# A change to a kernel

A Trainium2 kernel in raw Bass. Each change is traced through the code before it is run; then its result is given, and at the end why.

## The inputs

From the reference program:

~~~python
kernel_name = 'mk_gnn_resnorm_d2_gnn_r32_e9f945'
~~~

The reference program's inputs, by name, type and shape:

~~~text
x: float32 [3125, 128]
src: int32 [100000]
dst: int32 [100000]
edge_attr_16: float32 [100000, 16]
edge_weight: float32 [100000]
node_vec1: float32 [3125, 1]
L0_gnn_w_enc: float32 [128, 128]
L0_gnn_b_enc: float32 [128]
L0_gnn_g_enc: float32 [128]
L0_gnn_be_enc: float32 [128]
L0_gnn_w_time: float32 [32, 1]
L0_gnn_b_time: float32 [32]
L0_gnn_g_time: float32 [32]
L0_gnn_be_time: float32 [32]
L0_gnn_wm: float32 [2, 160, 320]
L0_gnn_bm: float32 [2, 160]
L0_gnn_gm: float32 [2, 160]
L0_gnn_bem: float32 [2, 160]
L0_gnn_wu: float32 [2, 160, 320]
L0_gnn_bu: float32 [2, 160]
L0_gnn_gu: float32 [2, 160]
L0_gnn_beu: float32 [2, 160]
L0_gnn_wg: float32 [2, 1, 160]
L0_gnn_bg: float32 [2, 1]
L0_gnn_w_out: float32 [128, 160]
L0_gnn_b_out: float32 [128]
L1_gnn_Wl: float32 [3, 128, 128]
L1_gnn_bl: float32 [3, 128]
L1_gnn_Wr: float32 [3, 128, 128]
L1_gnn_br: float32 [3, 128]
L1_gnn_We: float32 [3, 16, 128]
L1_gnn_att_w: float32 [3, 4, 32]
L1_gnn_bias: float32 [3, 128]
L1_gnn_gamma: float32 [3, 128]
L1_gnn_beta: float32 [3, 128]
L1_gnn_Wf: float32 [128, 128]
L1_gnn_bf: float32 [128]
~~~

## The kernel

This version passes the check below. Parts that the changes do not touch are left out, as marked.

~~~python
from contextlib import ExitStack
import concourse.bass as bass
from concourse import mybir
F32 = mybir.dt.float32
BF16 = mybir.dt.bfloat16
I32 = mybir.dt.int32
ALU = mybir.AluOpType
ACT = mybir.ActivationFunctionType
AX = mybir.AxisListType
N = 3125
E = 100000
B = 112
NB = 28
NP = B * NB
LASTB = N - (NB - 1) * B
C = 782
LASTC = E - 127 * C
T = 896
NQ = T // 4
ROWS = 128 * T
RW = 19
D = 160
# ... lines 23 to 28 stand in the diff
        self.own, self.last = own, (own, 0)
    def wait_ge(self, sem, value):
        if value > self.seen.get(sem.name, 0):
            self.eng.wait_ge(sem, value)
            self.seen[sem.name] = value
    def wait_own(self):
        self.wait_ge(*self.last)
    def done(self, inst, sem=None):
        sem = sem or self.own
        inst.then_inc(sem, 1)
        self.count[sem.name] = self.count.get(sem.name, 0) + 1
        self.last = (sem, self.count[sem.name])
        return self.last
def gnn_program(nc, a, out):
    with ExitStack() as ctx:
        def sb(name, shape, dt=F32):
            return ctx.enter_context(nc.sbuf_tensor(name, shape, dt))
        def sem(name):
            return ctx.enter_context(nc.semaphore(name))
# ... lines 48 to 53 stand in the diff
        W = sb("W", [128, T])
        BT = sb("BT", [1, NQ], I32)
        ident = sb("ident", [128, 128])
        identb = sb("identb", [128, 128], BF16)
        iota = sb("iota", [128, B])
        iotab = sb("iotab", [128, B], BF16)
        ones = sb("ones", [128, 128])
        rmask = sb("rmask", [B, 1])
# ... lines 62 to 67 stand in the diff
        def carve(n, parts=128):
            r = AR[0:parts, cur[0]:cur[0] + n]
            cur[0] += n
            assert cur[0] <= 48840, cur[0]
            return r
        X = carve(NB * 128, B).rearrange("p (b f) -> p b f", f=128)
# ... lines 74 to 80 left out
        sort_end = cur[0]
        HT1 = carve(3 * B).rearrange("p (g n) -> p g n", g=3)
        HT2 = carve(3 * B, 33).rearrange("p (g n) -> p g n", g=3)
# ... lines 84 to 104 left out
        ring0 = cur[0]
# ... lines 106 to 123 left out
        SSQ = carve(4 * 8).rearrange("p (g n) -> p g n", g=4)
# ... lines 125 to 130 left out
        one_row = ones[0:1, 0:B]
        k = [0]
# ... lines 133 to 171 stand in the diff
        SQ = tab_flat[0:B, 0:NB * D].rearrange("p (b f) -> p b f", f=D)
        SQ128 = SQ[:, :, 0:128]
# ... lines 174 to 199 left out
        def row(v1):
# ... lines 201 to 209 left out
        s_pool = sem("s_pool")
        s_ld = [sem(f"s_ld{i}") for i in range(4)]
        s_sc = [sem(f"s_sc{i}") for i in range(8)]
        s_w = [sem(f"s_w{i}") for i in range(14)]
        s_tab = sem("s_tab")
        s_rg = [sem(f"s_rg{i}") for i in range(4)]
        s_st = [sem(f"s_st{i}") for i in range(4)]
        s_nb = [sem(f"s_nb{i}") for i in range(4)]
        s_nl = [sem(f"s_nl{i}") for i in range(4)]
        s_g = [sem(f"s_g{i}") for i in range(32)]
        s_ste = [sem(f"s_ste{i}") for i in range(4)]
        s_r2 = sem("s_r2")
        s_o = sem("s_o")
        s_vown, s_sown, s_pown = sem("s_vown"), sem("s_sown"), sem("s_pown")
        s_dve, s_act, s_pe = sem("s_dve"), sem("s_act"), sem("s_pe")
        s_tp, s_ts, s_mm, s_aev, s_dev = (sem(n) for n in ("s_tp", "s_ts", "s_mm", "s_aev", "s_dev"))
# ... lines 226 to 238 stand in the diff
                    "ga0 init0 pad0 gedge0 ga1 sum0 var0 hc0_0 hc0_1 hc0_2 hc0_3 "
# ... lines 240 to 248 stand in the diff
            i = PH.index(p)
            return NB * sum(SETS[:i]) + b * SETS[i] + s + 1 if b >= 0 else 0
        def mm_at(p, b):
            return NB * PH.index(p) + b + 1 if b >= 0 else 0
# ... lines 253 to 263 left out
        def tile_at(layer, t):
            return layer * T + t + 1 if t >= 0 else 0
        def gath_at(layer, t):
# ... lines 267 to 272 stand in the diff
            if cache.get("g") != g8 and cache.get("h") != g8:
                cache["h"], cache["vh"] = cache.get("g"), cache.get("v")
                _, vs = nc.values_load_multi_w_load_instructions(
                    BT[0:1, g8 * 4:g8 * 4 + 4], engines=[ENG[name]], min_val=0, max_val=NB,
                    skip_runtime_bounds_check_because="a sum of NB comparisons, so 0 to NB")
                cache["g"], cache["v"] = g8, vs
            return (cache["v"] if cache["g"] == g8 else cache["vh"])[j % 4]
# ... lines 280 to 323 stand in the diff
                    w.wait_ge(s_dve, DV["tw0"])
                else:
                    w.wait_ge(s_tab, 32 + 32 * (layer - 1))
                for t in range(T):
                    g = layer * T + t
                    if layer < 2:
                        if t >= 32:
                            w.wait_ge(s_sum, quad_at(layer, t // 4 - 8))
                        e.indirect_dma_start(
                            out=XJ1[:, t % 32, :], out_offset=None, in_=tabs_d[0][:, :],
                            in_offset=bass.IndirectOffsetOnAxis(ap=SRC[:, t:t + 1], axis=0)).then_inc(s_g[g % 32], 16)
                    else:
                        if t >= 32:
                            w.wait_ge(s_px, quad_at(layer - 2, t // 4 - 8))
                        e.indirect_dma_start(
                            out=XJ2[:, t % 32, :], out_offset=None, in_=tabs_d[1][:, :],
                            in_offset=bass.IndirectOffsetOnAxis(ap=SRC[:, t:t + 1], axis=0)).then_inc(s_g[g % 32], 16)
        def sync_program(e):
# ... lines 342 to 361 stand in the diff
            load(0, WE, a["w_encT"])
            load(0, BE, row(a["b_enc"]))
            load(0, WT[0:1, :], row(a["w_timeT"]))
            load(0, WT[1:2, :], row(a["b_time"]))
# ... lines 366 to 369 left out
            for l in range(2):
                w.wait_ge(s_dve, DV["henc"] if l == 0 else DV["edge0"])
# ... lines 372 to 381 left out
                w.wait_ge(s_dve, DV["henc"] if l == 0 else DV["h0_3"])
# ... lines 383 to 390 left out
                load(i, WU1v[:, 0, D:161], a["wg"][l, 0:128].unsqueeze(1))
                load(i, WU2v[0:32, 0, D:161], a["wg"][l, 128:D].unsqueeze(1))
# ... lines 393 to 400 stand in the diff
                            if g8 == 0:
                                w.wait_ge(s_dve, DV["tw0"])
                            w.wait_ge(s_ea, 2 * g8 - 6)
                            e.dma_start(RG[:, g8 % 4, :, :].rearrange("p t w -> p (t w)"),
                                        recv[:, g8 * 8 * RW:(g8 + 1) * 8 * RW]).then_inc(s_rg[g8 % 4], 16)
# ... lines 406 to 409 left out
                else:
                    for g8 in range(T // 8 + 2):
                        if g8 < T // 8:
                            read_ste(e, w, 1, g8)
                        if g8 >= 2:
                            w.wait_ge(s_nbx, 2 * (g8 - 2) + 2)
                            n0 = 2 * (g8 - 2) % 8
                            e.dma_start(nbb_d[g8 - 2], NBB[:, n0:n0 + 2, :, :].rearrange("p g k n -> p (g k n)")).then_inc(
# ... lines 418 to 424 left out
            for l in range(3):
# ... lines 426 to 438 left out
                w.wait_ge(s_dve, DV[f"ga{l}"])
                e.dma_start(TABG[B:128, :, :], WEx.unsqueeze(1).to_broadcast([16, NB + 1, 132])).then_inc(s_tab, 16)
                w.wait_ge(s_dve, DV[f"pad{l}"])
                e.dma_start(tabs_d[1].rearrange("(b p) f -> p b f", p=B), Z132).then_inc(s_tab, 16)
                for g8 in range(T // 8):
                    read_ste(e, w, l + 2, g8)
                    if l == 0 and g8 == 0:
                        for k4 in range(4):
                            w.wait_ge(s_nb[k4], 16 * (T // 8 // 4))
                    w.wait_ge(s_dve, DV[f"pad{l}"])
# ... lines 449 to 451 left out
                    n0 = 2 * g8 % 8
                    e.dma_start(NBB[:, n0:n0 + 2, :, :].rearrange("p g k n -> p (g k n)"), nbb_d[g8]).then_inc(s_nl[g8 % 4], 16)
# ... lines 454 to 457 left out
            e.dma_start(out[0:(NB - 1) * B, :].rearrange("(b p) f -> p b f", p=B), X[:, 0:NB - 1, :]).then_inc(s_o, 16)
            e.dma_start(out[(NB - 1) * B:N, :], X[0:LASTB, NB - 1, :]).then_inc(s_o, 16)
            w.wait_ge(s_o, 32)
        def read_ste(e, w, layer, g8):
            if layer == 1 and g8 == 0:
                for k4 in range(4):
                    w.wait_ge(s_st[k4], 16 * (T // 8 // 4))
# ... lines 465 to 473 left out
            e.dma_start(STE[:, g8 % 4, :], ste_d[g8]).then_inc(s_ste[g8 % 4], 16)
        def scalar_program(e):
# ... lines 476 to 489 stand in the diff
                w.wait_ge(s_mm, mm_at(p, b - 3))
                i = e.activation(ring1[:, r, :], PS[bank][:, 0:B], ACT.Copy)
                if two:
                    i = e.activation(ring2[0:32, r, :], PS[bank][0:32, 128:128 + B], ACT.Copy)
                done(i, s_ts)
            def root(x, scale, name):
                w.wait_ge(s_dve, DV[name])
                w.wait_ge(s_dve, DV["eps"])
                return e.activation(x, x, ACT.Sqrt, bias=eps[0:x.shape[0], :], scale=scale)
            w.wait_ge(s_dve, DV["ht1"])
# ... lines 500 to 503 left out
            for l in range(2):
                for b in range(-1, NB):
                    if b + 1 < NB:
                        turn_block(f"tab{l}", b + 1, 0, (b + 1) % 2, HT1, HT2, True)
                    if b >= 0:
                        w.wait_ge(s_mm, mm_at(f"tab{l}", b))
                        w.wait_ge(s_dve, DV["henc"] if l == 0 else DV[f"h0_{b // CH}"])
                        done(e.activation(Z[:, b, 0:D], PS[2 + b % 4][0:B, 0:D], ACT.Copy), s_aev)
                for j in range(-2 if l == 0 else 0, NQ + 1):
# ... lines 513 to 525 left out
                    if 0 <= j < NQ:
# ... lines 527 to 529 left out
                        for kk in range(4):
                            t = 4 * j + kk
                            w.wait_own()
                            done(e.activation(JK, PS[(t // 2) % 4][:, (t % 2) * D:(t % 2 + 1) * D], ACT.Square,
                                              accum_out=SSQ[:, j % 4, kk:kk + 1]))
                        w.wait_own()
                        done(e.activation(SSQ[:, j % 4, 4:8], SSQ[:, j % 4, 0:4], ACT.Sqrt, bias=eps[:, :], scale=1.0 / D), s_rms)
                    if 1 <= j <= NQ:
                        i = j - 1
                        if l > 0:
                            g8 = i // 2
                            w.wait_ge(s_oh, quad_at(1, i))
                            w.wait_ge(s_dve, DV["big"])
# ... lines 543 to 580 left out
            for l in range(3):
# ... lines 582 to 584 left out
                for j in range(NQ + 7):
                    def mb(t):
                        i, kk = t // 4, t % 4
# ... lines 588 to 591 left out
                    def relu(u):
# ... lines 593 to 595 left out
                        w.wait_ge(s_dve, DV[f"ga{l}"])
# ... lines 597 to 636 left out
                    if 5 <= j <= NQ + 4:
                        i = j - 5
                        w.wait_ge(s_nl[(i // 2) % 4], 16 * (l * (T // 32) + i // 8 + 1))
# ... lines 640 to 642 left out
                w.wait_ge(s_pe, PM[f"var{l}"])
                done(e.activation(RL[0:B, 0, 0:128], PS[0][0:B, 0:128], ACT.Sqrt, bias=eps[0:B, :], scale=1.0 / N), s_act)
            for b in range(-1, NB):
# ... lines 646 to 651 left out
                done(e.activation(Z128[:, b, :], PS[2 + b % 4][0:B, 0:128], ACT.Copy), s_aev)
                if b % CH == CH - 1:
                    q, lo = b // CH, b + 1 - CH
                    done(root(ssq33[:, lo:lo + CH], 1.0 / 128, f"y{q}_0"), s_act)
# ... lines 656 to 672 stand in the diff
                    turn_block("enc", b + 1, 0, X, (b + 1) % 2, False)
                if b < 0:
# ... lines 675 to 677 left out
                w.wait_ge(s_dve, DV["wenc"])
# ... lines 679 to 682 left out
            for l in range(2):
                p = f"tab{l}"
                for b in range(-1, NB):
                    if b + 1 < NB:
                        w.wait_ge(s_dve, DV["henc"] if l == 0 else DV[f"h0_{(b + 1) // CH}"])
# ... lines 688 to 698 left out
                for j in range(-2 if l == 0 else 0, NQ + 2):
# ... lines 700 to 707 left out
                    if 0 <= j < NQ:
# ... lines 709 to 715 left out
                        w.wait_ge(s_dve, DV["bt"])
# ... lines 717 to 733 left out
                for b in range(-1, NB):
                    if b + 1 < NB:
                        turn_block(p, b + 1, 0, H, (b + 1) % 2, True)
                        w.wait_ge(s_dve, DV[f"m{l}_{(b + 1) // CH}"])
# ... lines 738 to 760 left out
            for l in range(3):
# ... lines 762 to 776 left out
                for j in range(NQ + 6):
# ... lines 778 to 791 left out
                    def spread(t):
                        i, kk, bk = t // 4, t % 4, 3 + t % 2
# ... lines 794 to 836 left out
                w.wait_ge(s_dve, DV[f"sum{l}"])
# ... lines 838 to 852 left out
        def vector_program(e):
            w = Turn(e, s_vown)
            done = w.done
            def v(inst):
                w.done(inst)
            def mile(inst, name):
                _, n = w.done(inst, s_dve)
                assert n == DV[name], (n, name)
# ... lines 861 to 867 left out
            def sumsq(z3, sq, ssq, name):
                v(e.tensor_tensor(sq, z3, z3, ALU.mult))
                w.wait_own()
                mile(e.tensor_reduce(ssq, sq, AX.X, ALU.add), name)
            def inverse(ssq, name):
                w.wait_ge(s_act, AC[name])
                v(e.reciprocal(ssq, ssq))
# ... lines 875 to 958 stand in the diff
            mile(e.memset(X[:, NB - 1, :], 0.0), "xinit")
            w.wait_ge(s_w[0], 16 * 11)
            mean_free(WE.unsqueeze(1), mud[:, 0:1], 128)
# ... lines 962 to 967 left out
            mile(e.tensor_tensor(WT, WT, mud[0:2, 0:1].to_broadcast([2, 32]), ALU.subtract), "wenc")
# ... lines 969 to 981 left out
            mile(e.tensor_scalar(H, H, 0.0, None, ALU.max), "henc")
            def residual_norm(lo, name, act):
                Xc, Zc, nc_ = X[:, lo:lo + CH, :], Z128[:, lo:lo + CH, :], n33[:, lo:lo + CH]
# ... lines 985 to 995 left out
            for l in range(2):
# ... lines 997 to 1082 left out
                for q, lo in enumerate(range(0, NB, CH)):
# ... lines 1084 to 1090 left out
                    w.wait_ge(s_act, AC[f"tw{l}_{q}"])
# ... lines 1092 to 1106 left out
            for q, lo in enumerate(range(0, NB, CH)):
                Zc, Sc, nc_ = Z128[:, lo:lo + CH, :], SQ128[:, lo:lo + CH, :], n33[:, lo:lo + CH]
# ... lines 1109 to 1113 left out
                w.wait_ge(s_act, AC[f"on{q}"])
# ... lines 1115 to 1138 left out
            for l in range(3):
# ... lines 1140 to 1143 left out
                mile(e.memset(MALL, BIG), f"init{l}")
                for b in range(NB):
                    w.wait_ge(s_mm, mm_at(p, b))
# ... lines 1147 to 1153 stand in the diff
                    if 5 <= j <= NQ + 4:
                        i = j - 5
                        w.wait_ge(s_gp, quad_at(l, i))
# ... lines 1157 to 1282 left out
        def _(e):
            gpsimd_program(e)
        @block.scalar
        def _(e):
            scalar_program(e)
        @block.tensor
        def _(e):
            tensor_program(e)
        @block.vector
        def _(e):
            vector_program(e)
        @block.sync
        def _(e):
# ... lines 1296 to 1327 left out
~~~

## The check

Each version is built for the chip and then run in the instruction-level simulator with its race detector on. The run must end, and the outputs must be finite and agree with the reference within bounds. A version can fail by a data race, a semaphore race, a deadlock, NaN or inf, wrong values, a read of memory that it has not written, or a refusal by the build. The simulator fills memory that was never written with NaN and refuses most reads of bytes that still belong to an earlier tile.

## Change 1, to the kernel above

~~~diff
--- before.py
+++ after.py
@@ -23,6 +23,20 @@
 BIG = -float(2 ** 100)
 LN_EPS = 1e-5
 CH = 7
+KD = 56
+PART = 132
+PARTS = [(q, q * PART, min((q + 1) * PART, C)) for q in (4, 5, 0, 1, 2, 3)]
+SEL = float(2 ** 20)
+def sort_groups():
+    return [(q, c, min(c + 4, hi)) for q, lo, hi in PARTS for c in range(lo, hi, 4)]
+SG = sort_groups()
+NSG = len(SG)
+NPAD = PARTS[0][2] - PARTS[0][1] + PARTS[1][2] - PARTS[1][1]
+ORDER = [c for _, lo, hi in SG for c in range(lo, hi)]
+TILES = [0]
+for _, lo, hi in SG:
+    TILES.append(TILES[-1] + hi - lo)
+LOADS = [(lo, min(lo + 16, hi)) for _, a, hi in PARTS for lo in range(a, hi, 16)]
 class Turn:
     def __init__(self, eng, own):
         self.eng, self.seen, self.count = eng, {}, {}
@@ -48,6 +62,7 @@
         rec_d = nc.dram_tensor("rec_d", (ROWS + 128, RW), F32).ap()
         ste_d = nc.dram_tensor("ste_d", (T // 8, 128, 1024), F32).ap()
         nbb_d = nc.dram_tensor("nbb_d", (T // 8, 128, 8 * B), BF16).ap()
+        key_d = nc.dram_tensor("key_d", (2, C, 128), BF16).ap()
         tabs_d = [nc.dram_tensor("ptab_d", (NP, D), F32).ap(), nc.dram_tensor("gtab_d", (NP, 132), F32).ap()]
         SRC = sb("SRC", [128, T], I32)
         DL = sb("DL", [128, T])
@@ -62,6 +77,7 @@
         padc = sb("padc", [B, 1])
         eps = sb("eps", [128, 1])
         bigc = sb("bigc", [128, 1])
+        mone = sb("mone", [128, 1])
         AR = sb("AR", [128, 48840])
         PS = [ctx.enter_context(nc.psum_tensor(f"PS{i}", [128, 512], F32)) for i in range(8)]
         cur = [0]
@@ -133,39 +149,46 @@
         def tmp(n, parts=128):
             r = AR[0:parts, k[0]:k[0] + n]
             k[0] += n
-            assert k[0] <= sort_end
+            assert k[0] <= ring0, (k[0], ring0)
             return r
-        EA = tmp(C * 16)
+        HC = C // 2
+        EA = tmp(HC * 16)
         REC = AR[:, ring0:ring0 + C * RW]
+        rowi = AR[:, ring0 + C * RW:ring0 + C * RW + C].bitcast(I32)
+        BC = AR[0:112, ring0 + C * (RW + 1):ring0 + C * (RW + 1) + 2048].bitcast(BF16).rearrange("p (g n) -> p g n", g=2)
+        e0 = ring0 + C * (RW + 1) + 2048
+        tio, tb = AR[0:1, e0:e0 + NQ], AR[0:1, e0 + NQ:e0 + 2 * NQ]
         dsti = tmp(C).bitcast(I32)
         srci = tmp(C).bitcast(I32)
         wraw = tmp(C)
         dstf = tmp(C)
-        pos = tmp(C)
-        bacc = tmp(C)
-        ga = tmp(C)
-        gb = tmp(C)
-        mk = tmp(C)
-        sc = tmp(C)
-        eidx = tmp(C)
-        rowi = AR[:, ring0 + C * RW:ring0 + C * RW + C].bitcast(I32)
-        onesC = tmp(C)
-        PADT = tmp(T // 16 * RW)
+        hii = tmp(C).bitcast(I32)
+        hib = tmp(C // 2).bitcast(BF16)
+        lob = tmp(C // 2).bitcast(BF16)
+        padadd = tmp(NPAD)
+        PADT = tmp(T // 32 * RW)
         LT = tmp(128)
-        CG = tmp(NB + 1)
-        CN = tmp(NB)
+        NEG = tmp(64).bitcast(BF16)
+        onesb = tmp(KD // 2).bitcast(BF16)
+        iop, iot = tmp(1), tmp(1)
+        HS = tmp(KD, KD)
+        SB = tmp(KD, KD)
+        TOT = tmp(KD)
+        OFF = tmp(KD)
+        CN, NT, TE, BS = tmp(NB), tmp(NB), tmp(NB), tmp(NB)
         NTi = tmp(NB).bitcast(I32)
-        NT = tmp(NB)
-        TE = tmp(NB)
-        OFF = tmp(NB)
-        BS = tmp(NB)
-        tio = tmp(NQ, 1)
-        tb = tmp(NQ, 1)
+        onesN = tmp(NB)
+        KT = AR[:, e0 + 2 * NQ:e0 + 2 * NQ + 256].bitcast(BF16).rearrange("p (g w n) -> p g w n", g=2, w=2)
+        RHS = tmp(3 * KD, 112).rearrange("p (g n) -> p g n", g=3)
+        OTR = tmp(3 * 512, 112).rearrange("p (g n) -> p g n", g=3)
+        EQR = tmp(2 * 256).bitcast(BF16).rearrange("p (g n) -> p g n", g=2)
+        OH = [tmp(112 * PART // 2).bitcast(BF16).rearrange("p (k c) -> p k c", k=112) for _ in range(2)]
+        POSF, POSG = tmp(16), tmp(16)
+        posi, lane, tile_ = tmp(16).bitcast(I32), tmp(16).bitcast(I32), tmp(16).bitcast(I32)
         RECv = REC.rearrange("p (c w) -> p c w", w=RW)
         RECi = REC.bitcast(I32).rearrange("p (c w) -> p c w", w=RW)
         PADv = PADT.rearrange("p (t w) -> p t w", w=RW)
         recv = rec_d[0:ROWS, :].rearrange("(p t) w -> p (t w)", p=128)
-        CUTS = ((0, 80), (80, 280), (280, C))
         REC2 = AR[:, ring0:ring0 + T * RW]
         R2 = REC2.rearrange("p (t w) -> p t w", w=RW)
         R2i = REC2.bitcast(I32).rearrange("p (t w) -> p t w", w=RW)
@@ -226,13 +249,17 @@
         s_sum, s_rms, s_ut, s_vt, s_wt, s_scat, s_acc = (
             sem(n) for n in ("s_sum", "s_rms", "s_ut", "s_vt", "s_wt", "s_scat", "s_acc"))
         s_oh, s_ea, s_turn, s_ste_ev, s_nbx = (sem(n) for n in ("s_oh", "s_ea", "s_turn", "s_ste_ev", "s_nbx"))
+        s_tr, s_tev, s_ot, s_gm, s_eq, s_cv, s_hs, s_xp, s_xr, s_row, s_koh, s_hp = (
+            sem(n) for n in ("s_tr", "s_tev", "s_ot", "s_gm", "s_eq", "s_cv", "s_hs", "s_xp", "s_xr", "s_row", "s_koh", "s_hp"))
+        s_key = [sem(f"s_key{i}") for i in range(2)]
+        s_bc = [sem(f"s_bc{i}") for i in range(2)]
         s_e, s_relu, s_att, s_lin, s_hi, s_spread, s_mb = (
             sem(n) for n in ("s_e", "s_relu", "s_att", "s_lin", "s_hi", "s_spread", "s_mb"))
         s_tree, s_mn, s_r1, s_gp, s_arg, s_p, s_px, s_oh2, s_scat2, s_acc2, s_stb = (
             sem(n) for n in ("s_tree", "s_mn", "s_r1", "s_gp", "s_arg", "s_p", "s_px", "s_oh2", "s_scat2", "s_acc2", "s_stb"))
         def places(names):
             return {n: i + 1 for i, n in enumerate(names.split())}
-        DV = places("eps big identb iotab ht1 padea cn bt row0 rec0 row1 rec1 row2 rec2 tinit xinit wenc sumsq0 sumsq1 henc "
+        DV = places("eps big identb padea keys neg dl hs sb iotab bt ht1 tinit xinit wenc sumsq0 sumsq1 henc "
                     "w0 wu0 tw0 edge0 m0_0 m0_1 m0_2 m0_3 us0_0 h0_0 us0_1 h0_1 us0_2 h0_2 us0_3 h0_3 "
                     "w1 wu1 edge1 m1_0 m1_1 m1_2 m1_3 us1_0 h1_0 us1_1 h1_1 us1_2 h1_2 us1_3 h1_3 "
                     "on0 x0_0 x0_1 on1 x1_0 x1_1 on2 x2_0 x2_1 on3 x3_0 x3_1 "
@@ -240,9 +267,10 @@
                     "init1 pad1 gedge1 ga2 sum1 var1 hc1_0 hc1_1 hc1_2 hc1_3 "
                     "init2 pad2 gedge2 sum2 var2 hc2_0 hc2_1 hc2_2 hc2_3 "
                     "y0_0 y0_1 y1_0 y1_1 y2_0 y2_1 y3_0 y3_1")
-        AC = places("ea rms0 rms1 us0_0 tw0_0 us0_1 tw0_1 us0_2 tw0_2 us0_3 tw0_3 us1_0 tw1_0 us1_1 tw1_1 us1_2 tw1_2 us1_3 tw1_3 "
+        AC = places("rec1 rec0 rms0 rms1 us0_0 tw0_0 us0_1 tw0_1 us0_2 tw0_2 us0_3 tw0_3 us1_0 tw1_0 us1_1 tw1_1 us1_2 tw1_2 us1_3 tw1_3 "
                     "on0 x0 on1 x1 on2 x2 on3 x3 sd0 sd1 sd2 y0 y1 y2 y3")
-        PM = places("rank tot mu0 var0 mu1 var1 mu2 var2")
+        PM = places("tot cinit mu0 var0 mu1 var1 mu2 var2")
+        PL = places("ident0 ones ident iota dsti srci wraw padt0 padt1 padt lt0 lt rhs0 rhs iop pad0 pad tio onesb onesN rmask0 rmask padc0 padc")
         PH = ("enc", "tab0", "upd0", "tab1", "upd1", "out", "gat0", "gat1", "gat2", "fin")
         SETS = [2 if p in ("upd0", "upd1") else 1 for p in PH]
         def tp_at(p, b, s=0):
@@ -267,6 +295,10 @@
             return 16 * ((layer * T + t) // 32 + 1)
         def ste_at(layer, g8):
             return 16 * (((layer - 1) * (T // 8) + g8) // 4 + 1)
+        def load_of(c):
+            return next(i for i, (lo, hi) in enumerate(LOADS) if lo <= c < hi)
+        def groups_up_to(i):
+            return sum(1 for _, lo, _ in SG if load_of(lo) <= i)
         ENG = {"vector": mybir.EngineType.DVE, "tensor": mybir.EngineType.PE}
         def block_of(cache, name, j):
             g8 = j // 4
@@ -280,44 +312,58 @@
         def gpsimd_program(e):
             w = Turn(e, s_pool)
             done = w.done
-            done(e.memset(ident[:, :], 0.0))
-            done(e.memset(ones[:, :], 1.0))
-            w.wait_ge(s_pool, 1)
-            done(e.affine_select(out=ident[:, :], in_=ident[:, :], compare_op=ALU.not_equal, fill=1.0,
-                                 base=0, pattern=[[-1, 128]], channel_multiplier=1))
-            done(e.iota(iota[:, :], [[1, B]], base=0, channel_multiplier=0, allow_small_or_imprecise_dtypes=True))
-            done(e.memset(dsti, 4000))
-            done(e.memset(srci, 0))
-            done(e.memset(wraw, 0.0))
-            done(e.memset(PADT, 0.0))
-            w.wait_own()
-            done(e.memset(PADv[:, :, 1:2], -1.0))
-            w.wait_own()
-            done(e.memset(PADv.bitcast(I32)[:, :, 0:1], N))
-            done(e.iota(eidx, [[1, C]], base=0, channel_multiplier=C, allow_small_or_imprecise_dtypes=True))
-            done(e.memset(LT, 1.0))
-            w.wait_own()
-            done(e.affine_select(out=LT, in_=LT, compare_op=ALU.is_gt, fill=0.0, base=0,
-                                 pattern=[[1, 128]], channel_multiplier=-1))
-            done(e.iota(tio, [[1, NQ]], base=0, channel_multiplier=0, allow_small_or_imprecise_dtypes=True))
-            done(e.memset(onesC, 1.0))
-            done(e.memset(rmask[:, :], 1.0))
-            w.wait_own()
-            done(e.affine_select(out=rmask[:, :], in_=rmask[:, :], compare_op=ALU.is_gt, fill=0.0, base=LASTB,
-                                 pattern=[[0, 1]], channel_multiplier=-1))
-            done(e.memset(padc[:, :], 0.0))
-            w.wait_own()
-            done(e.affine_select(out=padc[:, :], in_=padc[:, :], compare_op=ALU.is_gt, fill=BIG, base=LASTB,
-                                 pattern=[[0, 1]], channel_multiplier=-1))
-            w.wait_ge(s_act, AC["ea"])
-            w.wait_ge(s_ld[3], 16 * 16)
-            for n, (c0, c1) in enumerate(CUTS):
-                w.wait_ge(s_dve, DV[f"rec{n}"])
-                for c in range(c0, c1):
-                    w.wait_ge(s_sc[c % 8], 16 * (c // 8))
-                    e.indirect_dma_start(
-                        out=rec_d[:, :], out_offset=bass.IndirectOffsetOnAxis(ap=rowi[:, c:c + 1], axis=0),
-                        in_=REC[:, c * RW:(c + 1) * RW], in_offset=None).then_inc(s_sc[c % 8], 16)
+            def mile(inst, name):
+                _, n = w.done(inst)
+                assert n == PL[name], (n, name)
+            mile(e.memset(ident[:, :], 0.0), "ident0")
+            mile(e.memset(ones[:, :], 1.0), "ones")
+            w.wait_ge(s_pool, PL["ident0"])
+            mile(e.affine_select(out=ident[:, :], in_=ident[:, :], compare_op=ALU.not_equal, fill=1.0,
+                                 base=0, pattern=[[-1, 128]], channel_multiplier=1), "ident")
+            mile(e.iota(iota[:, :], [[1, B]], base=0, channel_multiplier=0, allow_small_or_imprecise_dtypes=True), "iota")
+            mile(e.memset(dsti, 4000), "dsti")
+            mile(e.memset(srci, 0), "srci")
+            mile(e.memset(wraw, 0.0), "wraw")
+            mile(e.memset(PADT, 0.0), "padt0")
+            w.wait_own()
+            mile(e.memset(PADv[:, :, 1:2], -1.0), "padt1")
+            w.wait_own()
+            mile(e.memset(PADv.bitcast(I32)[:, :, 0:1], N), "padt")
+            mile(e.memset(LT, 1.0), "lt0")
+            w.wait_own()
+            mile(e.affine_select(out=LT, in_=LT, compare_op=ALU.is_gt, fill=0.0, base=0,
+                                 pattern=[[1, 128]], channel_multiplier=-1), "lt")
+            mile(e.memset(RHS, 0.0), "rhs0")
+            w.wait_own()
+            mile(e.affine_select(out=RHS, in_=RHS, compare_op=ALU.not_equal, fill=SEL, base=-KD,
+                                 pattern=[[0, 3], [-1, KD]], channel_multiplier=1), "rhs")
+            mile(e.iota(iop, [[1, 1]], base=0, channel_multiplier=1, allow_small_or_imprecise_dtypes=True), "iop")
+            mile(e.iota(padadd, [[1, NPAD]], base=ROWS - E + PARTS[0][1], channel_multiplier=C, allow_small_or_imprecise_dtypes=True), "pad0")
+            w.wait_own()
+            mile(e.affine_select(out=padadd, in_=padadd, compare_op=ALU.is_ge, fill=0.0, base=PARTS[0][1] - E,
+                                 pattern=[[1, NPAD]], channel_multiplier=C), "pad")
+            mile(e.iota(tio, [[1, NQ]], base=0, channel_multiplier=0, allow_small_or_imprecise_dtypes=True), "tio")
+            mile(e.memset(onesb, 1.0), "onesb")
+            mile(e.memset(onesN, 1.0), "onesN")
+            mile(e.memset(rmask[:, :], 1.0), "rmask0")
+            w.wait_own()
+            mile(e.affine_select(out=rmask[:, :], in_=rmask[:, :], compare_op=ALU.is_gt, fill=0.0, base=LASTB,
+                                 pattern=[[0, 1]], channel_multiplier=-1), "rmask")
+            mile(e.memset(padc[:, :], 0.0), "padc0")
+            w.wait_own()
+            mile(e.affine_select(out=padc[:, :], in_=padc[:, :], compare_op=ALU.is_gt, fill=BIG, base=LASTB,
+                                 pattern=[[0, 1]], channel_multiplier=-1), "padc")
+            w.wait_ge(s_dve, DV["dl"])
+            w.wait_ge(s_act, AC["rec1"])
+            w.wait_ge(s_ld[3], 16 * 32)
+            for n, c in enumerate(ORDER):
+                if n == NPAD:
+                    w.wait_ge(s_act, AC["rec0"])
+                w.wait_ge(s_row, n // 16 + 1)
+                w.wait_ge(s_sc[n % 8], 16 * (n // 8))
+                e.indirect_dma_start(
+                    out=rec_d[:, :], out_offset=bass.IndirectOffsetOnAxis(ap=rowi[:, n:n + 1], axis=0),
+                    in_=REC[:, c * RW:(c + 1) * RW], in_offset=None).then_inc(s_sc[n % 8], 16)
             for layer in range(5):
                 if layer < 2:
                     w.wait_ge(s_tab, 16 * (layer + 1))
@@ -342,20 +388,31 @@
             w = Turn(e, s_o)
             def load(i, dst, src):
                 e.dma_start(dst, src).then_inc(s_w[i], 16)
-            w.wait_ge(s_pool, 5)
+            w.wait_ge(s_pool, PL["dsti"])
             e.dma_start(dsti[0:127, :], a["dst"][0:127 * C].rearrange("(p c) -> p c", c=C)).then_inc(s_ld[0], 16)
             e.dma_start(dsti[127:128, 0:LASTC], a["dst"][127 * C:E].rearrange("(p c) -> p c", p=1)).then_inc(s_ld[0], 16)
-            w.wait_ge(s_pool, 6)
+            w.wait_ge(s_pool, PL["srci"])
             e.dma_start(srci[0:127, :], a["src"][0:127 * C].rearrange("(p c) -> p c", c=C)).then_inc(s_ld[1], 16)
             e.dma_start(srci[127:128, 0:LASTC], a["src"][127 * C:E].rearrange("(p c) -> p c", p=1)).then_inc(s_ld[1], 16)
-            w.wait_ge(s_pool, 7)
+            w.wait_ge(s_pool, PL["wraw"])
             e.dma_start(wraw[0:127, :], a["ew"][0:127 * C].rearrange("(p c) -> p c", c=C)).then_inc(s_ld[1], 16)
             e.dma_start(wraw[127:128, 0:LASTC], a["ew"][127 * C:E].rearrange("(p c) -> p c", p=1)).then_inc(s_ld[1], 16)
-            w.wait_ge(s_pool, 10)
-            for i in range(16):
-                e.dma_start(recv[:, i * (T // 16) * RW:(i + 1) * (T // 16) * RW], PADT).then_inc(s_ld[3], 16)
+            for i, c0 in enumerate(range(0, C, 128)):
+                c1 = min(c0 + 128, C)
+                w.wait_ge(s_tev, i + 1)
+                for h in range(2):
+                    e.dma_start(key_d[h, c0:c1, :], KT[0:c1 - c0, i % 2, h, :]).then_inc(s_key[i % 2], 16)
+            w.wait_ge(s_key[0], 32 * 4)
+            w.wait_ge(s_key[1], 32 * 3)
+            for i, (c0, c1) in enumerate(LOADS):
+                if i >= 2:
+                    w.wait_ge(s_ot, groups_up_to(i - 2))
+                for h in range(2):
+                    e.dma_start(BC[h * KD:(h + 1) * KD, i % 2, 0:(c1 - c0) * 128],
+                                key_d[h, c0:c1, :].rearrange("c p -> (c p)").unsqueeze(0).to_broadcast(
+                                    [KD, (c1 - c0) * 128])).then_inc(s_bc[i % 2], 16)
             w.wait_ge(s_dve, DV["xinit"])
-            w.wait_ge(s_ld[3], 16 * 16)
+            w.wait_ge(s_ld[3], 16 * 32)
             load(0, X[:, 0:NB - 1, :], a["x"][0:(NB - 1) * B, :].rearrange("(b p) f -> p b f", p=B))
             load(0, X[0:LASTB, NB - 1, :], a["x"][(NB - 1) * B:N, :])
             load(0, trow[0:1, 0:N], a["tvec"].unsqueeze(0))
@@ -393,8 +450,8 @@
                 load(i, WU2v[32:33, 0, 0:D], row(a["bu"][l]))
                 load(i, WU2v[32:33, 0, D:161], a["bg"][l:l + 1, :])
                 if l == 0:
-                    for c in range(C - 8, C):
-                        w.wait_ge(s_sc[c % 8], 16 * (c // 8 + 1))
+                    for n in range(C - 8, C):
+                        w.wait_ge(s_sc[n % 8], 16 * (n // 8 + 1))
                     e.dma_start(REC2, recv, max_dma_last_dim=16384).then_inc(s_r2, 16)
                     for g8 in range(T // 8 + 3):
                         if g8 < T // 8:
@@ -476,14 +533,51 @@
             w = Turn(e, s_sown)
             done = w.done
             eav = a["ea"].rearrange("n w -> (n w)")
+            eam = eav[0:127 * C * 16].rearrange("(p c) -> p c", p=127)
+            eal = eav[127 * C * 16:E * 16].rearrange("(p c) -> p c", p=1)
+            def half(h):
+                n = min(HC, LASTC - h * HC) * 16
+                e.dma_start(EA[0:127, :], eam[:, h * HC * 16:(h + 1) * HC * 16]).then_inc(s_ld[2], 16)
+                e.dma_start(EA[127:128, 0:n], eal[:, h * HC * 16:h * HC * 16 + n]).then_inc(s_ld[2], 16)
+            def to_rec(h):
+                return e.activation(RECv[:, h * HC:(h + 1) * HC, 3:19], EA.rearrange("p (c w) -> p c w", w=16), ACT.Copy)
             w.wait_ge(s_dve, DV["padea"])
-            e.dma_start(EA[0:127, :], eav[0:127 * C * 16].rearrange("(p c) -> p c", p=127)).then_inc(s_ld[2], 16)
-            e.dma_start(EA[127:128, 0:LASTC * 16], eav[127 * C * 16:E * 16].rearrange("(p c) -> p c", p=1)).then_inc(s_ld[2], 16)
+            half(1)
+            w.wait_ge(s_pool, PL["padt"])
+            for i in range(32):
+                e.dma_start(recv[:, i * (T // 32) * RW:(i + 1) * (T // 32) * RW], PADT).then_inc(s_ld[3], 16)
+            for i, c0 in enumerate(range(0, C, 128)):
+                nc_ = min(128, C - c0)
+                w.wait_ge(s_tr, i + 1)
+                if i >= 2:
+                    w.wait_ge(s_key[i % 2], 32 * (i // 2))
+                done(e.activation(KT[0:nc_, i % 2, :, :],
+                                  PS[6 + i % 2][0:nc_, 0:128].bitcast(BF16).rearrange("p (h n) -> p h n", h=2), ACT.Copy), s_tev)
             w.wait_ge(s_ld[1], 64)
             e.activation(RECi[:, :, 0], srci, ACT.Copy)
             e.activation(RECv[:, :, 2], wraw, ACT.Copy)
             w.wait_ge(s_ld[2], 32)
-            done(e.activation(RECv[:, :, 3:19], EA.rearrange("p (c w) -> p c w", w=16), ACT.Copy), s_act)
+            done(to_rec(1), s_act)
+            w.wait_ge(s_act, AC["rec1"])
+            half(0)
+            w.wait_ge(s_pool, PL["rhs"])
+            for g in range(NSG + 1):
+                if g < NSG:
+                    nt = TILES[g + 1] - TILES[g]
+                    w.wait_ge(s_gm, g + 1)
+                    if g >= 2:
+                        w.wait_ge(s_xp, TILES[g - 1])
+                    done(e.activation(EQR[:, g % 2, 0:nt * 128], PS[4 + g % 2][:, 0:nt * 128], ACT.Relu, bias=mone[:, 0:1]), s_eq)
+                if g >= 1:
+                    for n in range(TILES[g - 1], TILES[g]):
+                        if n == 0:
+                            w.wait_ge(s_pe, PM["cinit"])
+                        w.wait_ge(s_hs, n)
+                        w.wait_ge(s_xp, n - 2)
+                        done(e.activation(RHS[0:KD, n % 3, :], PS[3][0:KD, 0:KD], ACT.Copy), s_cv)
+                if g == 16:
+                    w.wait_ge(s_ld[2], 64)
+                    done(to_rec(0), s_act)
             def turn_block(p, b, s, bank, ring1, ring2, two):
                 r = b % 3
                 w.wait_ge(s_tp, tp_at(p, b, s))
@@ -656,17 +750,62 @@
         def tensor_program(e):
             w = Turn(e, s_pown)
             done = w.done
-            w.wait_ge(s_dve, DV["cn"])
-            w.wait_ge(s_pool, 13)
-            done(e.matmul(PS[0][:, 0:NB], LT, CN, start=True, stop=True), s_pe)
-            done(e.matmul(PS[1][:, 0:NB], ones[:, :], CN, start=True, stop=True), s_pe)
+            w.wait_ge(s_dve, DV["identb"])
+            w.wait_ge(s_dve, DV["keys"])
+            for i, c0 in enumerate(range(0, C, 128)):
+                nc_ = min(128, C - c0)
+                w.wait_ge(s_tev, i - 1)
+                e.transpose(PS[6 + i % 2][0:nc_, 0:64].bitcast(BF16), lob[:, c0:c0 + nc_], identb[:, :])
+                done(e.transpose(PS[6 + i % 2][0:nc_, 64:128].bitcast(BF16), hib[:, c0:c0 + nc_], identb[:, :]), s_tr)
+            for q in range(6):
+                lo, hi = q * PART, min((q + 1) * PART, C)
+                w.wait_ge(s_koh, q + 1)
+                for c in range(lo, hi):
+                    x = e.matmul(PS[0][0:KD, 0:KD], OH[q % 2][:, 0:KD, c - lo], OH[q % 2][:, KD:112, c - lo],
+                                 start=(c == 0), stop=(c == C - 1))
+                done(x, s_hp)
+            w.wait_ge(s_dve, DV["hs"])
+            w.wait_ge(s_pool, PL["lt"])
+            e.matmul(PS[1][0:KD, 0:KD], LT[0:KD, 0:KD], HS, start=True, stop=True)
+            done(e.matmul(PS[2][:, 0:KD], ones[0:KD, :], HS, start=True, stop=True), s_pe)
+            w.wait_ge(s_dve, DV["sb"])
+            done(e.matmul(PS[3][0:KD, 0:KD], ident[0:KD, 0:KD], SB, start=True, stop=True), s_pe)
+            w.wait_ge(s_pool, PL["onesb"])
+            for g in range(NSG + 1):
+                if g < NSG:
+                    nt = TILES[g + 1] - TILES[g]
+                    o = PS[4 + g % 2]
+                    w.wait_ge(s_ot, g + 1)
+                    w.wait_ge(s_eq, g - 1)
+                    e.matmul(o[:, 0:nt * 128].rearrange("p (k n) -> p k n", k=nt), identb[:, :],
+                             NEG.unsqueeze(1).to_broadcast([128, nt, 128]), start=True, stop=False, skip_group_check=True)
+                    for kk in range(nt):
+                        x = OTR[:, g % 3, kk * 128:(kk + 1) * 128]
+                        i = e.matmul(o[:, kk * 128:(kk + 1) * 128], x, x, start=False, stop=(kk == nt - 1), skip_group_check=True)
+                    done(i, s_gm)
+                if g >= 1:
+                    i = g - 1
+                    q, c0, _ = SG[i]
+                    buf = q % 2
+                    w.wait_ge(s_koh, q + 1 if q >= 4 else q + 7)
+                    for n in range(TILES[i], TILES[i + 1]):
+                        kk = n - TILES[i]
+                        c = c0 + kk - q * PART
+                        w.wait_ge(s_cv, n + 1)
+                        done(e.matmul(PS[3][0:KD, 0:KD], OH[buf][:, 0:KD, c], OH[buf][:, KD:112, c],
+                                      start=False, stop=True, skip_group_check=True), s_hs)
+                        w.wait_ge(s_xr, n // 8 - 1)
+                        o = PS[1 + (n // 8) % 2][:, (n % 8) * KD:(n % 8 + 1) * KD]
+                        e.matmul(o, OTR[:, i % 3, kk * 128:(kk + 1) * 128], RHS[:, n % 3, :], start=True, stop=False, skip_group_check=True)
+                        w.wait_ge(s_eq, i + 1)
+                        done(e.matmul(o, EQR[:, i % 2, kk * 128:(kk + 1) * 128], onesb, start=False, stop=True, skip_group_check=True), s_xp)
             def turn_block(p, b, s, src, bank, two):
                 w.wait_ge(s_ts, tp_at(p, b - 2, s))
                 i = e.transpose(PS[bank][:, 0:B], src[:, b, 0:128], ident[0:B, 0:B])
                 if two:
                     i = e.transpose(PS[bank][0:32, 128:128 + B], src[:, b, 128:D], ident[0:B, 0:B])
                 done(i, s_tp)
-            w.wait_ge(s_pool, 3)
+            w.wait_ge(s_pool, PL["ident"])
             w.wait_ge(s_w[0], 16 * 11)
             for b in range(-1, NB):
                 if b + 1 < NB:
@@ -875,84 +1014,124 @@
                 w.wait_own()
             mile(e.memset(eps[:, :], LN_EPS), "eps")
             mile(e.memset(bigc[:, :], BIG), "big")
-            w.wait_ge(s_pool, 3)
+            v(e.memset(mone[:, :], -1.0))
+            w.wait_ge(s_pool, PL["ident"])
             mile(e.tensor_copy(identb[:, :], ident[:, :]), "identb")
-            w.wait_ge(s_pool, 4)
-            mile(e.tensor_copy(iotab[:, :], iota[:, :]), "iotab")
-            mile(e.memset(HT2[32:33, :, :], 1.0), "ht1")
-            mile(e.memset(EA[96:128, LASTC * 16:C * 16], 0.0), "padea")
+            mile(e.memset(EA[96:128, (LASTC - HC) * 16:HC * 16], 0.0), "padea")
             w.wait_ge(s_ld[0], 32)
             v(e.tensor_copy(dstf, dsti))
-            v(e.memset(bacc, 0.0))
-            v(e.memset(pos, 0.0))
-            for b in range(NB + 1):
-                w.wait_own()
-                v(e.tensor_scalar(ga, dstf, float(B * b), 0.0, ALU.is_ge, ALU.add, accum_out=CG[:, b:b + 1]))
-            w.wait_own()
-            mile(e.tensor_tensor(CN, CG[:, 0:NB], CG[:, 1:NB + 1], ALU.subtract), "cn")
+            w.wait_own()
+            v(e.tensor_scalar(hii, dstf, 4681.0, 2048.0, ALU.mult, ALU.add))
+            w.wait_own()
+            v(e.tensor_scalar(hii, hii, 18, None, ALU.arith_shift_right))
+            w.wait_own()
+            v(e.tensor_scalar(hii, hii, KD - 1, None, ALU.min))
+            w.wait_own()
+            v(e.tensor_copy(hib, hii))
+            mile(e.scalar_tensor_tensor(lob, hii, -float(KD), dstf, ALU.mult, ALU.add), "keys")
+            w.wait_own()
+            def onehots(n):
+                q = n % 6
+                lo, hi = q * PART, min((q + 1) * PART, C)
+                if 2 <= n < 6:
+                    w.wait_ge(s_hp, n - 1)
+                elif n >= 6:
+                    i = n - 6
+                    w.wait_ge(s_hs, sum(b - a_ for _, a_, b in PARTS[0:i + 1]))
+                for kk in range(112):
+                    x = e.tensor_scalar(OH[q % 2][:, kk, 0:hi - lo], (lob if kk < KD else hib)[:, lo:hi], float(kk % KD), None, ALU.is_equal)
+                done(x, s_koh)
+            for n in range(2):
+                onehots(n)
+            w.wait_ge(s_pool, PL["lt"])
+            mile(e.tensor_scalar(NEG, LT, -1.0, 2.0, ALU.add, ALU.mult), "neg")
+            w.wait_ge(s_pool, PL["iop"])
+            v(e.tensor_scalar(iot, iop, float(KD), -float(KD), ALU.is_ge, ALU.mult))
+            w.wait_own()
+            v(e.tensor_tensor(iop, iop, iot, ALU.add))
+            v(e.tensor_scalar(hii, hii, 1, None, ALU.arith_shift_right))
+            w.wait_own()
+            mile(e.scalar_tensor_tensor(RECv[:, :, 1], hii, -float(B), dstf, ALU.mult, ALU.add), "dl")
+            for n in range(2, 6):
+                onehots(n)
+            w.wait_ge(s_hp, 6)
+            mile(e.tensor_copy(HS, PS[0][0:KD, 0:KD]), "hs")
             w.wait_ge(s_pe, PM["tot"])
-            v(e.tensor_scalar(NTi, PS[1][:, 0:NB], 511.0, None, ALU.add))
+            v(e.tensor_copy(TOT, PS[2][:, 0:KD]))
+            w.wait_own()
+            T2 = TOT.rearrange("p (b k) -> p b k", k=2)
+            O2 = OFF.rearrange("p (b k) -> p b k", k=2)
+            v(e.tensor_tensor(CN, T2[:, :, 0], T2[:, :, 1], ALU.add))
+            w.wait_own()
+            v(e.tensor_scalar(NTi, CN, 511.0, None, ALU.add))
             w.wait_own()
             v(e.tensor_scalar(NTi, NTi, 9, None, ALU.arith_shift_right))
             w.wait_own()
             v(e.tensor_copy(NT, NTi))
             w.wait_own()
-            w.wait_ge(s_pool, 15)
-            v(e.tensor_tensor_scan(TE, onesC[:, 0:NB], NT, 0.0, ALU.mult, ALU.add))
+            w.wait_ge(s_pool, PL["onesN"])
+            v(e.tensor_tensor_scan(TE, onesN, NT, 0.0, ALU.mult, ALU.add))
             w.wait_own()
             v(e.tensor_tensor(BS, TE, NT, ALU.subtract))
             w.wait_own()
-            v(e.scalar_tensor_tensor(OFF, BS, 512.0, PS[0][:, 0:NB], ALU.mult, ALU.add))
+            v(e.tensor_scalar(O2[:, :, 0], BS, 512.0, None, ALU.mult))
+            w.wait_own()
+            v(e.tensor_tensor(O2[:, :, 1], O2[:, :, 0], T2[:, :, 0], ALU.add))
+            w.wait_own()
+            mile(e.tensor_tensor(SB, PS[1][0:KD, 0:KD], OFF[0:KD, :], ALU.add), "sb")
+            def placed(n1):
+                n0 = (n1 - 1) // 16 * 16
+                m = n1 - n0
+                w.wait_own()
+                v(e.tensor_scalar(posi[:, 0:m], POSF[:, 0:m], -SEL, None, ALU.add))
+                w.wait_own()
+                v(e.tensor_scalar(lane[:, 0:m], posi[:, 0:m], 127, None, ALU.bitwise_and))
+                v(e.tensor_scalar(tile_[:, 0:m], posi[:, 0:m], 7, None, ALU.arith_shift_right))
+                w.wait_own()
+                p = min(NPAD - n0, m)
+                if p > 0:
+                    v(e.scalar_tensor_tensor(POSG[:, 0:m], lane[:, 0:m], float(T), tile_[:, 0:m], ALU.mult, ALU.add))
+                    w.wait_own()
+                    w.wait_ge(s_pool, PL["pad"])
+                    v(e.tensor_tensor(POSG[:, 0:p], POSG[:, 0:p], padadd[:, n0:n0 + p], ALU.add))
+                    w.wait_own()
+                    done(e.tensor_copy(rowi[:, n0:n1], POSG[:, 0:m]), s_row)
+                else:
+                    done(e.scalar_tensor_tensor(rowi[:, n0:n1], lane[:, 0:m], float(T), tile_[:, 0:m], ALU.mult, ALU.add), s_row)
+            for g in range(NSG + 3):
+                if g < NSG:
+                    q, c0, c1 = SG[g]
+                    i = load_of(c0)
+                    x0 = (c0 - LOADS[i][0]) * 128
+                    w.wait_ge(s_bc[i % 2], 32 * (i // 2 + 1))
+                    if g >= 3:
+                        w.wait_ge(s_xp, TILES[g - 2])
+                    done(e.tensor_scalar(OTR[:, g % 3, 0:(c1 - c0) * 128], BC[:, i % 2, x0:x0 + (c1 - c0) * 128], iop[0:112, :], None, ALU.is_equal), s_ot)
+                if g in (48, 81, 114, 147):
+                    onehots(6 + (48, 81, 114, 147).index(g))
+                if g >= 3:
+                    for m in range(TILES[g - 3] // 8, -(-TILES[g - 2] // 8)):
+                        n1 = min(8 * m + 8, C)
+                        if n1 <= TILES[g - 2]:
+                            w.wait_ge(s_xp, n1)
+                            done(e.tensor_reduce(POSF[:, 8 * (m % 2):8 * (m % 2) + n1 - 8 * m],
+                                                 PS[1 + m % 2][:, 0:(n1 - 8 * m) * KD].rearrange("p (k n) -> p k n", n=KD), AX.X, ALU.max), s_xr)
+                            if n1 == C or m % 2:
+                                placed(n1)
+            w.wait_own()
+            w.wait_ge(s_pool, PL["iota"])
+            mile(e.tensor_copy(iotab[:, :], iota[:, :]), "iotab")
+            w.wait_ge(s_pool, PL["tio"])
             v(e.memset(tb, 0.0))
             for b in range(NB):
                 w.wait_own()
                 v(e.scalar_tensor_tensor(tb, tio, TE[0:1, b:b + 1], tb, ALU.is_ge, ALU.add))
             w.wait_own()
             mile(e.tensor_copy(BT[:, :], tb), "bt")
-            for n, (c0, c1) in enumerate(CUTS):
-                d_, ga_, gb_, mk_, sc_, pos_, bacc_, one_, row_, idx_ = (
-                    x[:, c0:c1] for x in (dstf, ga, gb, mk, sc, pos, bacc, onesC, rowi, eidx))
-                gg = [ga_, gb_]
-                w.wait_own()
-                v(e.tensor_scalar(ga_, d_, 0.0, None, ALU.is_ge))
-                for b in range(NB):
-                    lo, hi = gg[b % 2], gg[(b + 1) % 2]
-                    w.wait_own()
-                    v(e.tensor_scalar(hi, d_, float(B * (b + 1)), None, ALU.is_ge))
-                    w.wait_own()
-                    v(e.tensor_tensor(mk_, lo, hi, ALU.subtract))
-                    w.wait_own()
-                    v(e.tensor_tensor_scan(sc_, one_, mk_, OFF[:, b:b + 1], ALU.mult, ALU.add))
-                    after = w.last
-                    v(e.scalar_tensor_tensor(bacc_, mk_, float(B * b), bacc_, ALU.mult, ALU.add))
-                    w.wait_ge(*after)
-                    if c1 < C:
-                        v(e.tensor_copy(OFF[:, b:b + 1], sc_[:, c1 - c0 - 1:c1 - c0]))
-                        w.wait_own()
-                    v(e.scalar_tensor_tensor(sc_, sc_, -1.0, mk_, ALU.add, ALU.mult))
-                    w.wait_own()
-                    v(e.tensor_tensor(pos_, pos_, sc_, ALU.add))
-                mi, ti = ga_.bitcast(I32), gb_.bitcast(I32)
-                w.wait_own()
-                v(e.tensor_copy(row_, pos_))
-                w.wait_own()
-                v(e.tensor_scalar(mi, row_, 127, None, ALU.bitwise_and))
-                v(e.tensor_scalar(ti, row_, 7, None, ALU.arith_shift_right))
-                w.wait_own()
-                v(e.scalar_tensor_tensor(pos_, mi, float(T), ti, ALU.mult, ALU.add))
-                w.wait_own()
-                w.wait_ge(s_pool, 11)
-                v(e.tensor_scalar(mk_, idx_, float(E), None, ALU.is_ge))
-                w.wait_own()
-                v(e.scalar_tensor_tensor(sc_, idx_, float(ROWS - E), mk_, ALU.add, ALU.mult))
-                w.wait_own()
-                v(e.tensor_tensor(pos_, pos_, sc_, ALU.add))
-                w.wait_own()
-                mile(e.tensor_copy(row_, pos_), f"row{n}")
-                mile(e.tensor_tensor(RECv[:, c0:c1, 1], d_, bacc_, ALU.subtract), f"rec{n}")
-            w.wait_own()
-            w.wait_ge(s_act, AC["ea"])
-            w.wait_ge(s_ld[3], 256)
+            mile(e.memset(HT2[32:33, :, :], 1.0), "ht1")
+            w.wait_own()
+            w.wait_ge(s_act, AC["rec0"])
+            w.wait_ge(s_ld[3], 16 * 32)
             v(e.memset(trow, 1.0))
             w.wait_own()
             mile(e.memset(trow[0:1, N:NP], 0.0), "tinit")
@@ -1147,7 +1326,7 @@
                     done(e.tensor_tensor(Z132[:, b, :], PS[2 + b % 2][0:B, 0:132], BLb, ALU.add), s_dev)
                     done(e.tensor_tensor(TABG[0:B, b, :], PS[4 + b % 2][0:B, 0:132], BRb, ALU.add), s_dev)
                 w.wait_own()
-                w.wait_ge(s_pool, 19)
+                w.wait_ge(s_pool, PL["padc"])
                 mile(e.tensor_scalar(Z132[:, NB - 1, 128:132], Z132[:, NB - 1, 128:132], padc[:, :], None, ALU.add), f"pad{l}")
                 cv, cs = {}, {}
                 for j in range(NQ + 7):
~~~

### Trace

1. Hunks in order.
   - Constants: KD=56, PARTS in order 4,5,0,1,2,3, SG, TILES, LOADS.
   - `key_d` in DRAM; `mone` in SBUF; arena temporaries laid out again up to `ring0`. BC, KT, tio and tb sit after `rowi`.
   - Sixteen semaphores; new DV, AC, PM and PL lists; `load_of`, `groups_up_to`.
   - GpSimd: milestones, RHS, iop, padadd, scatter in ORDER.
   - Sync: key stores and broadcast loads. Scalar: EA halves, KT, EQR, RHS copies.
   - Tensor: transposes, histogram in bank 0, prefixes in 1 and 2, running base in 3, equality in 4 and 5, positions in 1 and 2.
   - Vector: keys, one-hots, OTR, `placed`; `padc` wait renamed.

2. Counts. Parts 4,0,1,2,3 have 33 groups each; part 5 (660 to 782) has 31, its last of two tiles. NSG=196, NPAD=254, TILES[64]=254, TILES[196]=782. PL lists ident0, ones, ident, iota, dsti through padc in the order of the `mile` calls. DV runs eps, big, identb, padea, keys, neg, dl, hs, sb, iotab, bt, ht1, tinit, xinit, the same as the code. AC is rec1 then rec0; PM is tot then cinit. The asserts hold.

3. Space. The temporaries add to about 29,428 words against `ring0`. The upper part needs 18,392 words above `ring0`, of 48,840. So `ring0` must lie between 29,428 and 30,448. The carves that set it are left out, so this stays open.

4. Is `hii` really dst//56? 4681*56=262136, and 2048 covers a deficit of 8 per step: at k=55 it is 440. The top residue gives 257455+2048 < 262144. The product 3124*4681 is below 2^24, so it is exact. Padding 4000 clamps to 55 and leaves lo=920, which matches no column 0..55. Thus padding does not enter the histogram. The later `hii >> 1` gives dst//112 for `dl`. The arithmetic is right.

5. Early dependencies. `hib` is written with s_vown and `lob` with "keys"; PE waits only on keys. VectorE is a strict FIFO by the Trainium skill's PSUM page, and hib precedes keys; the visibility warning of its VectorE page is met, since the keys semaphore is waited on and an instruction stands between. PE transpose i waits `s_tev` i-1, so bank 6+i%2 was evacuated. KT slot i%2 is rewritten after `s_key[i%2]` reaches 32*(i//2): i=2 needs 32, i=6 needs 96. Sync's final waits are 128 and 96, for four and three trips of two DMAs. Every increment must have arrived, so no partial DMA count can satisfy them. The bf16 transposes write 128 contiguous elements starting on a 4-byte boundary, which keeps every pair aligned.

6. One-hots. `onehots(2)` waits s_hp 1 (q=0 finished), `onehots(5)` waits 4. Buffers then hold q=4 and q=5, exactly the first two PARTS. `onehots(6)` at g=48 waits s_hs 132; g=81 waits 254; g=114 waits 386; g=147 waits 518. PE asks s_koh 7 for q=0, at group 64. Group 32 is accumulated in PE trip 33, needing s_ot 34, already given at vector g=33. Can vector at 48 block what it awaits? Its reductions have reached group 43, so no.

7. Base computation. `LT[0:KD,0:KD]` gives sums over smaller lo; ones gives column totals on all 128 partitions. OFF puts the even hi at BS*512 and the odd one after it. SB takes one PSUM input only. The ident matmul with start=True puts SB in bank 3 and sets its bits, so `start=False` additions accumulate.

8. Main loop, first trip: vector writes OTR slot 0, s_ot 1. PE writes bank 4 with NEG and then x by x; scalar makes EQR and s_eq 1. Trip 1: scalar handles n=0 after cinit, s_cv 1; PE accumulates bank 3, s_hs 1; scalar n=1 waits s_hs 1. So bank 3 reads and writes alternate and no bank collision can arise. RHS slot n%3 waits s_xp n-2, meaning tile n-3 finished. OTR slot g%3 waits TILES[g-2], so group g-3 finished. EQR waits TILES[g-1], so group g-2 finished. Bank 4+g%2 waits s_eq g-1. All reuse distances agree.

9. Position banks. Tile n writes bank 1+(n//8)%2 and waits s_xr n//8-1. Eight tiles use 448 columns. `start=True` clears the bank's bits, but earlier tiles there have both matmuls done and keep data; no other matmul to that bank comes between a tile's pair. Vector reduces m after s_xp n1 covers all its tiles.
   Middle trip: tile 272 (group 68, PE trip 69) needs s_xr 33, that is m=32 with n1=264. Vector reduces it at g=69, after OTR(69), waiting only for group 66. No cycle. Last: m=97, n1=782, 14 columns, s_row 49; the scatter's n=781 asks 49.

10. Value of a position. Rows 56..111 of RHS hold SEL at p-56=n; so the max picks column hi, SEL plus base plus rank. EQR is 1 only where j>i and both keys match (0+2-1); one match gives 0. The sum stays under 2^24, and subtracting SEL gives the position. Padding yields 0, then padadd ROWS+(c-686), at most ROWS+95, inside 128 extra rows. In trip n0=240, p=14 columns get padadd; from 256 the other branch runs.

11. BC loads. Slot i%2 waits `groups_up_to(i-2)` readers and vector waits 32*(i//2+1). The two halves on one semaphore are both required. Sixteen columns of 128 fill 2048 bf16. iop is 0..55 twice, matching lob and hib halves.

12. REC. The second EA load follows `AC["rec1"]`; the first 254 columns scattered are 528..781, all in half 1 (391 up). rec0 is awaited at n=254. PADT goes out in 32 DMAs of 28 tiles, and 512 on s_ld[3] precedes any scatter. EA tail: padea clears from 295*16 on before half(1) loads.

13. Handover. OH now overlies HT2, since the old temporaries end at 23,733 or later. The memset "ht1" was moved to the end, after s_xp 782, and PE has then finished its reads in program order. xinit waits rec0, so EA is free. X loads and "enc" follow xinit, so banks 0 to 2 are free. REC2 waits the last eight scatters.

14. Weighing: no fault was found. The riskiest access is the reuse of the OH buffers and of HT2 over them; `w.wait_ge(s_hs, sum(...))` and s_xp 782 close it. The remaining doubt is the arena bound, where `ring0` is not shown, and builder rules for strided bf16 operands. The forecast is that it passes.

Verdict before the run: it passes the check (chance of passing: 83 in 100).

### Result

The version passed the check.

## Why change 1 passed

A near version failed with a semaphore race:

~~~text
SemaphoreRace: Activation (I-17833) waits for semaphore $207 s_key >= 32, which can be met by SP (I-167088) (incremented it to 16), SP (I-167089) (incremented it to 32) and also by SP (I-167091) (incremented it to 48), SP (I-167092) (incremented it to 64): on hardware the wait may pass after either.
~~~

From that version to this one (the hunks that bear on the fault; one other is left out):

~~~diff
--- before.py
+++ after.py
@@ -250,6 +250,7 @@
             sem(n) for n in ("s_sum", "s_rms", "s_ut", "s_vt", "s_wt", "s_scat", "s_acc"))
         s_oh, s_ea, s_turn, s_ste_ev, s_nbx = (sem(n) for n in ("s_oh", "s_ea", "s_turn", "s_ste_ev", "s_nbx"))
-        s_tr, s_tev, s_key, s_ot, s_gm, s_eq, s_cv, s_hs, s_xp, s_xr, s_row, s_koh, s_hp = (
-            sem(n) for n in ("s_tr", "s_tev", "s_key", "s_ot", "s_gm", "s_eq", "s_cv", "s_hs", "s_xp", "s_xr", "s_row", "s_koh", "s_hp"))
+        s_tr, s_tev, s_ot, s_gm, s_eq, s_cv, s_hs, s_xp, s_xr, s_row, s_koh, s_hp = (
+            sem(n) for n in ("s_tr", "s_tev", "s_ot", "s_gm", "s_eq", "s_cv", "s_hs", "s_xp", "s_xr", "s_row", "s_koh", "s_hp"))
+        s_key = [sem(f"s_key{i}") for i in range(2)]
         s_bc = [sem(f"s_bc{i}") for i in range(2)]
         s_e, s_relu, s_att, s_lin, s_hi, s_spread, s_mb = (
@@ -401,6 +402,7 @@
                 w.wait_ge(s_tev, i + 1)
                 for h in range(2):
-                    e.dma_start(key_d[h, c0:c1, :], KT[0:c1 - c0, i % 2, h, :]).then_inc(s_key, 16)
-            w.wait_ge(s_key, 16 * 14)
+                    e.dma_start(key_d[h, c0:c1, :], KT[0:c1 - c0, i % 2, h, :]).then_inc(s_key[i % 2], 16)
+            w.wait_ge(s_key[0], 32 * 4)
+            w.wait_ge(s_key[1], 32 * 3)
             for i, (c0, c1) in enumerate(LOADS):
                 if i >= 2:
@@ -549,5 +551,5 @@
                 w.wait_ge(s_tr, i + 1)
                 if i >= 2:
-                    w.wait_ge(s_key, 32 * (i - 1))
+                    w.wait_ge(s_key[i % 2], 32 * (i // 2))
                 done(e.activation(KT[0:nc_, i % 2, :, :],
                                   PS[6 + i % 2][0:nc_, 0:128].bitcast(BF16).rearrange("p (h n) -> p h n", h=2), ACT.Copy), s_tev)
~~~

The tightest place is the reuse of a `KT` slot by the Scalar engine while Sync's stores from it may still be reading. Each slot now has its own semaphore: stores use `.then_inc(s_key[i % 2], 16)`, and the rewrite waits `w.wait_ge(s_key[i % 2], 32 * (i // 2))`.

At i=2 the wait needs 32 on `s_key[0]`. Only tile 0's two stores can have raised it, since tile 2's stores wait `w.wait_ge(s_tev, i + 1)`, which needs the very activation that is waiting. The same holds for every later trip, and Sync's closing waits of 128 and 96 are the full counts of four and three trips.

The near version used one `s_key` and `32 * (i - 1)`, so 32 at i=2. Tile 1's stores could be in flight on that semaphore too. The message says exactly this: the wait for 32 can be met by the pair counted to 16 and 32, or by the pair counted to 48 and 64. The deciding rule is in the message, and the Trainium skill's page on DMA states it too: with two DMAs in flight on one semaphore, later completions can fill the count of a wait for the earlier one alone; the page advises one semaphore per in-flight slot.

On a chip. No chip run of this version is shown, and a pass in the simulator leaves that open.

The trace in hindsight. The forecast was right. Step 5 decided it: it counted `s_key[i%2]` per slot and the closing 128 and 96. It did not name `w.wait_ge(s_tev, i + 1)`, which keeps tile i's stores off that semaphore until the rewrite of slot i%2 is done. Step 3's sums recount to 29,428 and 18,392 words; the pass settles that `ring0` fits. Step 13's "OH now overlies HT2" rests on left-out carves: the old sum of 23,733 bounds `sort_end` only from below. The pass also settles the doubt about strided bf16 operands for this build.

To carry over. When DMA stores from alternating buffers guard the buffers' reuse, check that every wait can be met only by its own buffer's DMAs: one semaphore per slot, with the next store on it held back until the wait has passed or the stores that the wait counts have completed.
